# A change to a kernel

A Trainium2 kernel in raw Bass. Each change is traced through the code before it is run; then its result is given, and at the end why.

## The inputs

From the reference program:

~~~python
kernel_name = 'mk_adaln_d1_jaxref_r4_9b581e'
~~~

The reference program's inputs, by name, type and shape:

~~~text
L0_attn_x: float32 [8, 512, 256]
L0_attn_W_qkv: float32 [256, 768]
L0_attn_W_out: float32 [256, 256]
L0_ffn_wqkv: float32 [2, 256, 1536]
L0_ffn_q_scale: float32 [2, 64]
L0_ffn_k_scale: float32 [2, 64]
L0_ffn_wo: float32 [2, 512, 256]
L0_ffn_ln_g: float32 [2, 256]
L0_ffn_ln_b: float32 [2, 256]
L0_ffn_w1: float32 [2, 256, 1364]
L0_ffn_b1: float32 [2, 1364]
L0_ffn_w2: float32 [2, 682, 256]
L0_ffn_b2: float32 [2, 256]
L0_c: float32 [8, 256]
L0_wmod: float32 [256, 1536]
~~~

## The kernel

This version passes the check below. Parts that the changes do not touch are left out, as marked.

~~~python
from contextlib import ExitStack
import concourse.bass as bass
from concourse import mybir
ALU = mybir.AluOpType
ACT = mybir.ActivationFunctionType
AX_X = mybir.AxisListType.X
F32 = mybir.dt.float32
F32R = mybir.dt.float32r
BF16 = mybir.dt.bfloat16
P = 128
NEG = -1e30
EPS = 1e-5
def slopes(heads):
    start = 2.0 ** (-8.0 / heads)
    return [start ** (h + 1) for h in range(heads)]
def adaln_block(nc, x_in, wqkv1_in, wout_in, wqkv2_in, qs_in, ks_in, wo_in, lng_in, lnb_in,
                w1_in, b1_in, w2_in, b2_in, c_in, wmod_in, square_in, aug_in, select_in, rot_in, kscale_in, out):
    B, T, D = x_in.shape
    NT = T // P
    KD = D // P
    H1 = 16
    HD1 = D // H1
    DEPTH, _, W3 = wqkv2_in.shape
    INNER = W3 // 3
    HD2 = qs_in.shape[1]
    H2 = INNER // HD2
    HID = w2_in.shape[1]
    HT = (HID + P - 1) // P
    HREST = HID - (HT - 1) * P
    QK_SCALE = 8.0
    G = 4
    NG1 = H1 // G
    SLOPE = slopes(H1)
    STACK = 64 + aug_in.shape[0]
    RING = 3
    POS_ROW = 64
    with ExitStack() as ctx:
        def sb(name, shape, dt=F32):
            return ctx.enter_context(nc.sbuf_tensor(name, shape, dt))
        per_batch, first = {}, {}
        def sem(name, per=0, before=0):
            s = ctx.enter_context(nc.semaphore(name))
            per_batch[id(s)], first[id(s)] = per, before
            return s
        bank = [ctx.enter_context(nc.psum_tensor(f"bank{n}", [P, 512], F32)) for n in range(8)]
        square = sb("square", [P, 8, P])
        ident = square[:, 0, :]
        down, down_wrap, up, up_wrap = (square[:, n, :] for n in range(4, 8))
        ident_bf = sb("ident_bf", [P, P], BF16)
# ... lines 50 to 73 left out
        mod_dram = nc.dram_tensor("mod_scratch", [B, 6 * D], F32).ap()
        x_res = sb("x_res", [P, NT, D])
        x_ffn = sb("x_ffn", [P, NT, D])
        y = sb("y", [P, NT, D])
        hT = sb("hT", [P, KD, T])
        stats = sb("stats", [P, NT, 2, 6])
        mv = sb("mv", [P, 5, 2])
        wait_word = sb("wait_word", [P, 1])
        zero_one = sb("zero_one", [P, 2])
# ... lines 83 to 86 left out
        neg_max = sb("neg_max", [P, 2, G, NT])
        neg_max2 = sb("neg_max2", [P, 2, NT])
        diag = sb("diag", [P, G, T], BF16)
        ssq = sb("ssq", [P, 2, 2 * H2])
        rnorm = sb("rnorm", [P, 2, 2 * H2])
# ... lines 92 to 101 left out
        def part(a, n, pattern, **kw):
            return scratch[:, a * T:(a + n) * T].rearrange(pattern, **kw)
# ... lines 104 to 109 left out
        diag1 = [diag[:, n, :] for n in range(G)] + [more_diag[:, n, :] for n in range(G)]
# ... lines 111 to 120 left out
        onT2 = part(4, 4, "p (k q) -> p k q", k=H2 // 2)
# ... lines 122 to 139 left out
        VEC = 98
        POOL_SUMS = 2 * NT - NT // 2
        s_vec = sem("vector_step", VEC)
# ... lines 143 to 147 left out
        s_rstd = sem("rstd_ready", 4, before=1)
# ... lines 149 to 153 left out
        s_v = sem("v_projected", 2)
# ... lines 155 to 162 left out
        s_m1 = sem("maximum_taken", H1 * NT)
        s_d1 = sem("diagonal_ready", H1)
        s_t1 = sem("key_scores_ready", H1 * NT)
# ... lines 166 to 176 left out
        s_xT = sem("stream_transposed", DEPTH)
        s_zero = sem("first_column_zeroed", DEPTH)
        s_sT = sem("shifted_ready", DEPTH * KD)
        s_qk2 = sem("qk2_ready", DEPTH * 2 * NT)
        s_vp2 = sem("v2_ready", DEPTH * NT)
        s_sq = sem("squares_ready", DEPTH * 2 * NT)
        s_rt = sem("rotated_parts_ready", DEPTH * 2 * NT)
        s_ss = sem("square_sums_ready", DEPTH * NT)
        s_rsum = sem("rotated_sum_ready", DEPTH * POOL_SUMS)
        s_rn = sem("inverse_norm_ready", DEPTH * NT)
        s_qn = sem("heads_scaled", DEPTH * 2 * NT)
        s_v2 = sem("v2_copied", DEPTH * NT)
        s_tq = sem("pair_transposed", DEPTH * H2)
# ... lines 190 to 193 left out
        s_m2 = sem("local_maximum_taken", DEPTH * 2 * H2)
        s_d2 = sem("local_diagonal_ready", DEPTH * H2)
        s_t2 = sem("local_key_scores_ready", DEPTH * 2 * H2)
# ... lines 197 to 201 left out
        s_oq2 = sem("local_heads_transposed", DEPTH * NT)
        s_on2 = sem("local_heads_normed", DEPTH * NT)
        s_onT2 = sem("local_attn_transposed", DEPTH * 4)
        s_onTc2 = sem("local_attn_features_ready", DEPTH * 4)
        s_p2 = sem("local_attn_out_ready", DEPTH * 2)
        s_x2 = sem("stream_ready", DEPTH * 2)
        s_st = sem("half_stats_ready", DEPTH)
# ... lines 209 to 224 left out
        def at(i, s, k):
            assert k + first[id(s)] >= 1
            return i * per_batch[id(s)] + k + first[id(s)]
        PROJECTIONS = []
        for t in range(NT):
            PROJECTIONS.append((t, "qk"))
            if t >= 1:
                PROJECTIONS.append((t - 1, "v"))
        PROJECTIONS.append((NT - 1, "v"))
        def on_pool(t, n):
            return not (t % 2 and n)
        def pool_sums(l, t, n):
            return l * POOL_SUMS + sum(on_pool(a, b) for a in range(NT) for b in range(2) if (a, b) <= (t, n))
        N_CONST = [0]
        block = ctx.enter_context(nc.Block())
        def load_layer(e, l, what):
            if what == 0:
                e.dma_start(wqkv2[:, :, :], wqkv2_in[l].rearrange("(k p) n -> p k n", p=P)).then_inc(s_lw[0], 16)
            if what == 1:
                e.dma_start(wo[:, :, :], wo_in[l].rearrange("(k p) n -> p k n", p=P)).then_inc(s_lw[1], 16)
            if what == 2:
                e.dma_start(w1[:, :, :], w1_in[l].rearrange("(k p) n -> p k n", p=P)).then_inc(s_lw[2], 16)
            if what == 3:
                e.dma_start(w2[:, 0:HT - 1, :], w2_in[l, 0:(HT - 1) * P, :].rearrange("(k p) n -> p k n", p=P)).then_inc(s_lw[3], 16)
                e.dma_start(w2[0:HREST, HT - 1, :], w2_in[l, (HT - 1) * P:HID, :]).then_inc(s_lw[3], 16)
        @block.sync
        def _(e):
            def c(dst, src, thin=False):
                e.dma_start(dst, src, allow_slow_non_contiguous=thin).then_inc(s_const, 16)
                N_CONST[0] += 16
            c(silu[:, 0, :], c_in)
# ... lines 256 to 317 left out
            for n in range(4):
                e.wait_ge(s_lw[n], per_batch[id(s_lw[n])] * B + (32 if n == 3 else 16))
        @block.gpsimd
        def _(e):
# ... lines 322 to 330 left out
            e.wait_ge(s_cst_dve, 2)
            def power(dst, src, width):
                return e.tensor_tensor(dst, src, half_power[:, 0:width], ALU.pow)
            def fill(dst, word):
                n, a, b = dst.shape
                word = word.rearrange("p (a b) -> p a b", a=1).to_broadcast([n, a, b])
                return e.tensor_tensor(dst, word, word, ALU.mult)
            e.wait_ge(s_var, 1)
            power(rstd[:, :], small[:, 0, :], NT).then_inc(s_rstd, 1)
            e.wait_ge(s_mod_r, 1)
            with e.Fori(0, B) as i:
# ... lines 342 to 344 left out
                e.wait_ge(s_modr, at(i, s_modr, 16))
                e.tensor_tensor(wout_g[:, :, :], wout[:, :, :],
                                mod_row[:, 0:1, :].to_broadcast([P, KD, D]), ALU.mult).then_inc(s_wg, 1)
                e.wait_ge(s_var, at(i, s_var, 1))
                power(rstd[:, :], small[:, 0, :], NT).then_inc(s_rstd, 1)
                for a in range(2):
                    zero = slice(64 - 64 * a, 128 - 64 * a)
                    if a:
                        e.wait_ge(s_klow0, at(i, s_klow0, a))
                    else:
                        e.wait_ge(s_rstd, at(i, s_rstd, 1))
                    fill(k2_low[zero, a::2, :], zero_one[zero, 0:1]).then_inc(s_klow0, 1)
                e.wait_ge(s_klow0, at(i, s_klow0, 2))
                for l in range(DEPTH):
                    e.wait_ge(s_xT, at(i, s_xT, l + 1))
                    fill(hT[:, 1:2, 0:1], zero_one[:, 0:1]).then_inc(s_zero, 1)
                    for t in range(NT):
                        for n in range(2):
                            k = (l * NT + t) * 2 + n
                            dst = (q2, k2)[n]
                            if on_pool(t, n):
                                e.wait_ge(s_rt, at(i, s_rt, k + 1))
                                e.tensor_tensor(dst[:, t, :], rot_c[:, n, :], rot_s[:, n, :], ALU.add).then_inc(s_rsum, 1)
                        e.wait_ge(s_ss, at(i, s_ss, l * NT + t + 1))
                        power(rnorm[:, t % 2, :], ssq[:, t % 2, :], 2 * H2).then_inc(s_rn, 1)
                    e.wait_ge(s_var, at(i, s_var, 2 + l))
                    power(rstd[:, :], small[:, 5, :], NT).then_inc(s_rstd, 1)
                    e.wait_ge(s_y, at(i, s_y, NT * (l + 1)))
                    for n in range(2):
                        e.tensor_tensor(x_ffn[:, 2 * n:2 * n + 2, :], x_ffn[:, 2 * n:2 * n + 2, :],
                                        b2[:, l:l + 1, :].to_broadcast([P, 2, D]), ALU.add).then_inc(s_bias, 1)
                e.wait_ge(s_var, at(i, s_var, 4))
                power(rstd[:, :], small[:, 0, :], NT).then_inc(s_rstd, 1)
                e.wait_ge(s_x3, at(i, s_x3, 2 * DEPTH))
                e.tensor_tensor(x_ffn[:, :, :], x_ffn[:, :, :],
                                mod_row[:, 3:4, :].to_broadcast([P, NT, D]), ALU.mult).then_inc(s_gx, 1)
        @block.scalar
        def _(e):
            e.wait_ge(s_const, N_CONST[0])
            e.activation(silu[:, 1, :], silu[:, 0, :], ACT.Exp, scale=-1.0).then_inc(s_silu_e, 1)
            with e.Fori(0, B) as i:
# ... lines 386 to 390 left out
                def stack_rows(g, which):
                    m = g * G + which
                    e.wait_ge(s_sel, at(i, s_sel, m + 1))
                    if g >= RING:
                        e.wait_ge(s_t1, at(i, s_t1, G * NT * (g - RING + 1)))
                    b = bank[m % 2 if g == 0 else 7]
                    for a in range(2):
                        ins = e.activation((q_ring, k_ring)[which % 2][g % RING][0:POS_ROW, 2 * (which // 2) + a, :],
                                           b[64 * a:64 * a + 64, :], ACT.Copy)
                    ins.then_inc(s_stk, 1)
                def high_part(j):
                    e.wait_ge(s_qk, at(i, s_qk, j + 1))
                    e.activation(high1[:, j, :], bank[4 + j][:, :], ACT.Copy).then_inc(s_high, 1)
# ... lines 404 to 416 left out
                for g in range(NG1):
                    for step, kt in enumerate(reversed(range(NT))):
                        if g * NT + step >= 2:
                            e.wait_ge(s_pv1, at(i, s_pv1, g * NT + step - 1))
                        for h in range(G):
                            n += 1
                            e.wait_ge(s_t1, at(i, s_t1, n))
                            w = (kt + 1) * P
                            e.activation(probs1[:, kt % 2, h, 0:w], bank[2 + (n - 1) % 3][:, 0:w], ACT.Exp,
# ... lines 426 to 431 left out
                for l in range(DEPTH):
                    e.wait_ge(s_xT, at(i, s_xT, l + 1))
                    e.activation(hT[:, 0, :], bank[0][:, :], ACT.Copy).then_inc(s_sT, 1)
                    e.activation(hT[:, 1, 1:T], bank[1][:, 0:T - 1], ACT.Copy).then_inc(s_sT, 1)
                    for t, what in PROJECTIONS:
                        if what == "v":
                            e.wait_ge(s_vp2, at(i, s_vp2, l * NT + t + 1))
                            e.activation(v2[:, t, :], bank[4 + 3 * (t % 2)][:, :], ACT.Copy).then_inc(s_v2, 1)
                            continue
                        if t >= 1:
                            e.wait_ge(s_ss, at(i, s_ss, l * NT + t))
                        for n in range(2):
                            k = (l * NT + t) * 2 + n
                            e.wait_ge(s_qk2, at(i, s_qk2, k + 1))
                            e.activation(sq[:, n, :], bank[2 + n + 3 * (t % 2)][:, :], ACT.Square).then_inc(s_sq, 1)
                    def high2(pair):
                        for n in range(2):
                            e.wait_ge(s_tq, at(i, s_tq, (l * H2 // 2 + pair) * 2 + n + 1))
                            for a in range(2):
                                src = bank[n][64 * a:64 * a + 64, :]
                                own, other = slice(64 * a, 64 * a + 64), slice(64 - 64 * a, 128 - 64 * a)
                                dst = (q2_stack, k2_high)[n]
                                e.activation(dst[own, 2 * pair + a, :], src, ACT.Copy).then_inc(s_hi2, 1)
                                if n == 1:
                                    e.activation(dst[other, 2 * pair + a, :], src, ACT.Copy).then_inc(s_hi2, 1)
                    high2(0)
                    for h in range(H2 + 1):
                        if h >= 1:
# ... lines 460 to 462 left out
                            for n in range(2):
                                e.wait_ge(s_t2, at(i, s_t2, (l * H2 + g) * 2 + n + 1))
                                w = (512, 384)[n]
                                e.activation(probs2[g % 4][:, 512 * n:512 * n + w], bank[4 + n][:, 0:w],
# ... lines 467 to 487 left out
        def _(e):
            e.wait_ge(s_const, N_CONST[0])
            chain = [0]
            def setup_step():
                chain[0] += 1
                return 1
# ... lines 494 to 567 left out
            for t in range(NT):
                e.tensor_scalar(y[:, t, :], y[:, t, :], mv[:, 1 + t, 0:1], rstd[:, t:t + 1],
                                ALU.subtract, ALU.mult).then_inc(s_yn, 1)
            with e.Fori(0, B) as i:
                tally = [0]
                def own_step():
                    tally[0] += 1
                    return 1
                def whole_stats(src, t0=0):
                    for t in range(NT):
                        e.bn_stats(stats[:, t, 0, :], src[:, t, :]).then_inc(s_vec, own_step())
                    e.wait_ge(s_vec, at(i, s_vec, tally[0]))
                    e.memset(wait_word[:, :], 0.0)
                    for t in range(NT):
                        e.bn_aggr(mv[:, 1 + t, :], stats[:, t, 0, :]).then_inc(s_vec, own_step())
                    e.wait_ge(s_vec, at(i, s_vec, tally[0]))
                    e.tensor_scalar(small[:, 0, :], mv[:, 1:1 + NT, 1], EPS, None, ALU.add).then_inc(s_var, 1)
                for j in range(4):
                    e.wait_ge(s_high, at(i, s_high, j + 1))
                    e.tensor_tensor(low1[:, j, :], bank[4 + j][:, :], high1[:, j, :].bitcast(F32),
                                    ALU.subtract).then_inc(s_low, 1)
                def maxima1(g, h):
                    for it in range(NT):
                        n = (g * G + h) * NT + it
                        e.wait_ge(s_s1, at(i, s_s1, n + 1))
                        e.tensor_reduce(neg_max[:, g % 2, h, it:it + 1], bank[n % 2][:, it * P:T], AX_X, ALU.max,
                                        negate=True).then_inc(s_m1, 1)
                    e.wait_ge(s_m1, at(i, s_m1, (g * G + h + 1) * NT))
                    if g >= 2:
                        e.wait_ge(s_t1, at(i, s_t1, G * NT * (g - 1)))
                    for it in range(NT):
                        ins = e.tensor_scalar(diag1[(g * G + h) % 8][:, it * P:(it + 1) * P], ident_bf[:, :],
                                              neg_max[:, g % 2, h, it:it + 1], None, ALU.mult)
                    ins.then_inc(s_d1, 1)
                def heads1(g):
                    e.wait_ge(s_oq1, at(i, s_oq1, g + 1))
                    o = bank[7][:, :].rearrange("p (t h c) -> p t h c", t=NT, h=G)
                    rd = rden[:, 0, 0:NT * G].rearrange("p (t h o) -> p t h o", t=NT, o=1)
                    e.reciprocal(rd, o[:, :, :, HD1:HD1 + 1]).then_inc(s_vec, own_step())
                    e.wait_ge(s_vec, at(i, s_vec, tally[0]))
                    e.tensor_tensor(on1[:, :, g * G * HD1:(g + 1) * G * HD1].rearrange("p t (h c) -> p t h c", h=G),
                                    o[:, :, :, 0:HD1], rd.to_broadcast([P, NT, G, HD1]), ALU.mult).then_inc(s_on1, 1)
                def copy1(g):
                    e.wait_ge(s_pv1, at(i, s_pv1, (g + 1) * NT))
                    e.tensor_copy(oT1[:, g % 2, :], bank[5 + g % 2][:, :]).then_inc(s_o1, 1)
# ... lines 613 to 631 left out
                for t in range(NT):
                    e.scalar_tensor_tensor(x_ffn[:, t, :], x_res[:, t, :], mv[:, 1 + t, 0:1], mod_row[:, 2, :],
                                           ALU.subtract, ALU.mult).then_inc(s_vec, own_step())
                e.wait_ge(s_vec, at(i, s_vec, tally[0]))
                e.wait_ge(s_rstd, at(i, s_rstd, 1))
                for t in range(NT):
                    e.scalar_tensor_tensor(x_ffn[:, t, :], x_ffn[:, t, :], rstd[:, t:t + 1], mod_row[:, 1, :],
                                           ALU.mult, ALU.add).then_inc(s_xf, 1)
                for l in range(DEPTH):
                    sum_done = {}
                    def scaled(t):
                        e.wait_ge(s_rn, at(i, s_rn, l * NT + t + 1))
                        e.wait_ge(s_rsum, at(i, s_rsum, pool_sums(l, t, 1)))
                        if not on_pool(t, 1):
                            e.wait_ge(s_vec, at(i, s_vec, sum_done[t]))
                        for n in range(2):
                            dst = (q2, k2)[n][:, t, :].rearrange("p (h d) -> p h d", h=H2)
                            r = rnorm[:, t % 2, n * H2:(n + 1) * H2].rearrange("p (h o) -> p h o", o=1)
                            e.tensor_tensor(dst, dst, r.to_broadcast([P, H2, HD2]), ALU.mult).then_inc(s_qn, 1)
                    for t in range(NT):
                        for n in range(2):
                            k = (l * NT + t) * 2 + n
                            e.wait_ge(s_qk2, at(i, s_qk2, k + 1))
                            if t >= 1:
                                e.wait_ge(s_rsum, at(i, s_rsum, pool_sums(l, t - 1, n)))
                                if not on_pool(t - 1, n):
                                    e.wait_ge(s_vec, at(i, s_vec, sum_done[t - 1]))
                            src = bank[2 + n + 3 * (t % 2)][:, :].rearrange("p (h a d) -> p h a d", h=H2, a=2)
                            cos = rot[:, l, 2 * n, t, :].rearrange("p (o a d) -> p o a d", o=1, a=2)
# ... lines 661 to 665 left out
                            e.tensor_tensor(rot_s[:, n, :].rearrange(to, h=H2, a=2), src[:, :, ::-1, :],
                                            sin.to_broadcast([P, H2, 2, HD2 // 2]), ALU.mult).then_inc(s_rt, 1)
                            e.tensor_reduce(ssq[:, t % 2, n * H2:(n + 1) * H2],
                                            sq[:, n, :].rearrange("p (h d) -> p h d", h=H2), AX_X, ALU.add).then_inc(s_vec, own_step())
                        e.wait_ge(s_vec, at(i, s_vec, tally[0]))
                        e.tensor_scalar(ssq[:, t % 2, :], ssq[:, t % 2, :], 1e-24, None, ALU.max).then_inc(s_ss, 1)
                        if not on_pool(t, 1):
                            e.tensor_tensor(k2[:, t, :], rot_c[:, 1, :], rot_s[:, 1, :], ALU.add).then_inc(s_vec, own_step())
                            sum_done[t] = tally[0]
                        if t >= 1:
                            scaled(t - 1)
                    scaled(NT - 1)
                    def low2(pair):
                        for n in range(2):
                            for a in range(2):
                                h = 2 * pair + a
                                own, other = slice(64 * a, 64 * a + 64), slice(64 - 64 * a, 128 - 64 * a)
                                e.wait_ge(s_hi2, at(i, s_hi2, (l * H2 // 2 + pair) * 6 + (1 + a if n == 0 else 4 + 2 * a)))
                                high = (q2_stack, k2_high)[n]
                                dst = q2_stack[other, h, :] if n == 0 else k2_low[own, h, :]
                                e.tensor_tensor(dst, bank[n][own, :], high[own, h, :].bitcast(F32),
                                                ALU.subtract).then_inc(s_lo2, 1)
                    def maxima2(h):
                        for n in range(2):
                            k = (l * H2 + h) * 2 + n
                            e.wait_ge(s_s2, at(i, s_s2, k + 1))
                            e.tensor_reduce(neg_max2[:, h % 2, 2 * n:2 * n + 2],
                                            bank[2 + n][:, :].rearrange("p (t k) -> p t k", t=2), AX_X, ALU.max,
                                            negate=True).then_inc(s_m2, 1)
                        e.wait_ge(s_m2, at(i, s_m2, (l * H2 + h + 1) * 2))
                        if h >= G:
                            e.wait_ge(s_t2, at(i, s_t2, (l * H2 + h - G + 1) * 2))
                        for it in range(NT):
                            ins = e.tensor_scalar(diag[:, h % G, it * P:(it + 1) * P], ident_bf[:, :],
                                                  neg_max2[:, h % 2, it:it + 1], None, ALU.mult)
                        ins.then_inc(s_d2, 1)
                    def copy2(pair):
                        k = l * H2 // 2 + pair
                        e.wait_ge(s_pv2, at(i, s_pv2, k + 1))
                        e.tensor_copy(oT2[:, pair, :], bank[6][:, :]).then_inc(s_o2, 1)
                        if pair % 2:
                            e.tensor_copy(denT2[:, pair // 2, :], bank[7][:, :]).then_inc(s_dn, 1)
# ... lines 708 to 715 left out
                    for n in range(2):
                        e.wait_ge(s_dT, at(i, s_dT, l * 2 + n + 1))
                        e.reciprocal(rden[:, n, :].rearrange("p (k o) -> p k o", o=1),
                                     bank[n][:, :].rearrange("p (k c) -> p k c", c=32)[:, :, 0:1]).then_inc(s_vec, own_step())
                    e.wait_ge(s_vec, at(i, s_vec, tally[0]))
                    for it in range(NT):
                        e.wait_ge(s_oq2, at(i, s_oq2, l * NT + it + 1))
                        r = rden[:, it // 2, (it % 2) * H2:(it % 2 + 1) * H2].rearrange("p (h o) -> p h o", o=1)
                        e.tensor_tensor(on2[:, it, :].rearrange("p (h d) -> p h d", h=H2),
                                        bank[2 + it][:, :].rearrange("p (h d) -> p h d", h=H2),
                                        r.to_broadcast([P, H2, HD2]), ALU.mult).then_inc(s_on2, 1)
                    for k in (1, 3):
                        e.wait_ge(s_onT2, at(i, s_onT2, l * 4 + k + 1))
                        e.wait_ge(s_onTc2, at(i, s_onTc2, l * 4 + k))
                        e.tensor_copy(onT2[:, k, :], bank[(6, 7, 0, 1)[k]][:, :]).then_inc(s_onTc2, 1)
                    for n in range(2):
                        e.wait_ge(s_p2, at(i, s_p2, l * 2 + n + 1))
                        e.tensor_tensor(x_ffn[:, 2 * n:2 * n + 2, :], bank[2 + n][:, :].rearrange("p (t f) -> p t f", t=2),
                                        x_ffn[:, 2 * n:2 * n + 2, :], ALU.add).then_inc(s_x2, 1)
                    e.wait_ge(s_x2, at(i, s_x2, l * 2 + 2))
                    for t in range(NT):
                        for a in range(2):
                            e.bn_stats(stats[:, t, a, :], x_ffn[:, t, a * P:(a + 1) * P]).then_inc(s_vec, own_step())
                    e.wait_ge(s_vec, at(i, s_vec, tally[0]))
                    e.memset(wait_word[:, :], 0.0)
                    for t in range(NT):
                        e.bn_aggr(mv1[:, t, :], stats[:, t, 0, :]).then_inc(s_vec, own_step())
                    for t in range(NT):
                        ins = e.bn_aggr(mv[:, 1 + t, :], stats[:, t, 1, :])
# ... lines 745 to 747 left out
                    mean2, var2, delta, mean, quarter, var = (small[:, n, :] for n in (0, 1, 2, 3, 4, 5))
                    e.tensor_tensor(delta, moved[:, :, 0], mv1[:, :, 0], ALU.subtract).then_inc(s_vec, own_step())
                    e.tensor_tensor(mean2, moved[:, :, 0], mv1[:, :, 0], ALU.add).then_inc(s_vec, own_step())
                    e.tensor_tensor(var2, moved[:, :, 1], mv1[:, :, 1], ALU.add).then_inc(s_vec, own_step())
                    e.wait_ge(s_vec, at(i, s_vec, tally[0]))
                    e.tensor_scalar(mean, mean2, 0.5, None, ALU.mult).then_inc(s_vec, own_step())
                    e.tensor_scalar(var2, var2, 0.5, EPS, ALU.mult, ALU.add).then_inc(s_vec, own_step())
                    e.scalar_tensor_tensor(quarter, delta, 0.25, delta, ALU.mult, ALU.mult).then_inc(s_vec, own_step())
                    e.wait_ge(s_vec, at(i, s_vec, tally[0]))
                    e.tensor_tensor(var, quarter, var2, ALU.add).then_inc(s_var, 1)
                    e.wait_ge(s_rstd, at(i, s_rstd, 2 + l))
                    e.tensor_copy(shift_up[:, 0, 0:NT], rstd[:, :]).then_inc(s_vec, own_step())
                    e.tensor_tensor(shift_up[:, 1, 0:NT], rstd[:, :], mean, ALU.mult).then_inc(s_vec, own_step())
                    e.wait_ge(s_vec, at(i, s_vec, tally[0]))
                    e.tensor_copy(shift_up[:, 1, NT:NT + 1], shift_up[:, 1, 0:1]).then_inc(s_up, 1)
                    for t in range(NT):
# ... lines 764 to 794 left out
        def _(e):
# ... lines 796 to 808 left out
            with e.Fori(0, B) as i:
# ... lines 810 to 814 left out
                def project1(j):
                    col = (j % 2) * D + (j // 2) * P
                    for k in range(KD):
                        ins = e.matmul(bank[4 + j][:, :], wqkv1[:, k, col:col + P], hT[:, k, :],
                                       start=(k == 0), stop=(k == KD - 1))
                    ins.then_inc(s_qk, 1)
                def stack_rows(g, which):
                    m = g * G + which
                    rows = slice(64 * (g % 2) + 32 * (which // 2), 64 * (g % 2) + 32 * (which // 2) + 32)
                    j, n = 2 * (g // 2) + which % 2, which % 2
                    e.wait_ge(s_low, at(i, s_low, 4 if g == 1 else 2 * (g // 2) + 2))
                    if m == 2 or m == 3:
                        e.wait_ge(s_stk, at(i, s_stk, m - 1))
                    elif g:
                        e.wait_ge(s_stk, at(i, s_stk, m))
                        if g == RING and which >= 2:
                            e.wait_ge(s_on1, at(i, s_on1, 1))
                    b = bank[m % 2 if g == 0 else 7]
                    e.matmul(b[:, :], select[rows, 2 * n, :], high1[rows, j, :], start=True, stop=False)
                    e.matmul(b[:, :], select[rows, 2 * n + 1, :], low1[rows, j, :], start=False,
                             stop=True).then_inc(s_sel, 1)
                def scores1(g, h, it):
                    q, k = q_ring[g % RING], k_ring[g % RING]
                    n = (g * G + h) * NT + it
                    if g == 0 and h == 0 and it == 0:
                        e.wait_ge(s_stk, at(i, s_stk, G))
                        e.wait_ge(s_aug, at(i, s_aug, 16 * 2 * RING))
                    elif it == 0:
                        e.wait_ge(s_stk, at(i, s_stk, g * G + h // 2 * 2 + 2))
                    if n >= 2:
                        e.wait_ge(s_m1, at(i, s_m1, n - 1))
                    b = bank[n % 2]
                    e.matmul(b[:, it * P:T], q[0:STACK, h, it * P:(it + 1) * P],
                             k[0:STACK, h, it * P:T], start=True, stop=False, skip_group_check=True)
                    e.matmul(b[:, it * P:(it + 1) * P], ident_bf[:, :], low_bf[:, :], start=False, stop=True,
                             skip_group_check=True).then_inc(s_s1, 1)
                def key_scores1(g, kt, h):
                    q, k, slot = q_ring[g % RING], k_ring[g % RING], (g * G + h) % 8
                    n = (g * NT + NT - 1 - kt) * G + h
                    if n >= 3:
                        e.wait_ge(s_e1, at(i, s_e1, n - 2))
                    elif n == 0:
                        e.wait_ge(s_v1, at(i, s_v1, 2))
                        e.wait_ge(s_low, at(i, s_low, 4))
                    e.wait_ge(s_d1, at(i, s_d1, g * G + h + 1))
                    b, w = bank[2 + n % 3], (kt + 1) * P
                    e.matmul(b[:, 0:w], k[0:STACK, h, kt * P:w], q[0:STACK, h, 0:w],
                             start=True, stop=False, skip_group_check=True)
                    e.matmul(b[:, 0:w], ones_bf[:, :], diag1[slot][:, 0:w], start=False, stop=False,
                             skip_group_check=True)
                    e.matmul(b[:, kt * P:w], ident_bf[:, :], upp_bf[:, :], start=False, stop=True,
                             skip_group_check=True).then_inc(s_t1, 1)
                def values1(g, kt):
                    w = (kt + 1) * P
                    e.wait_ge(s_e1, at(i, s_e1, (g * NT + NT - kt) * G))
                    if kt == NT - 1 and g >= 2:
                        e.wait_ge(s_o1, at(i, s_o1, g - 1))
                    if kt == NT - 1 and g == 0:
                        e.wait_ge(s_v1one, at(i, s_v1one, 1))
                    for h in range(G):
                        ins = e.matmul(bank[5 + g % 2][32 * h:32 * h + 32, 0:w], v1[:, kt, g * G + h, :],
                                       probs1[:, kt % 2, h, 0:w], start=(kt == NT - 1), stop=(kt == 0),
                                       skip_group_check=True)
                    ins.then_inc(s_pv1, 1)
                def back1(g):
                    e.wait_ge(s_o1, at(i, s_o1, g + 1))
                    e.wait_ge(s_stk, at(i, s_stk, min(G * NG1, (g + 3) * G + 2)))
                    if g >= 1:
                        e.wait_ge(s_on1, at(i, s_on1, g))
                    for it in range(NT):
                        ins = e.transpose(bank[7][:, it * P:(it + 1) * P], oT1[:, g % 2, it * P:(it + 1) * P], ident)
                    ins.then_inc(s_oq1, 1)
# ... lines 887 to 889 left out
                for t in range(NT):
# ... lines 891 to 893 left out
                    if t % 2:
                        ins.then_inc(s_v, 1)
                e.wait_ge(s_x3, at(i, s_x3, 0))
                for j in (2, 3):
# ... lines 898 to 903 left out
                        if it == 1:
                            stack_rows(1, h)
                for g in range(NG1):
                    for step in range(NT):
                        kt = NT - 1 - step
                        for h in range(G):
                            key_scores1(g, kt, h)
                            if g + 1 < NG1:
                                scores1(g + 1, step, h)
                            if h == 1 and g + 2 < NG1:
                                stack_rows(g + 2, step)
                            if h == 1 and step == 1 and g:
# ... lines 916 to 921 left out
                back1(NG1 - 1)
                e.wait_ge(s_on1, at(i, s_on1, NG1))
                for t in range(NT):
                    for k in range(KD):
# ... lines 926 to 935 left out
                for l in range(DEPTH):
# ... lines 937 to 959 left out
                    def turn_pair(pair):
                        for n, src in enumerate((q2, k2)):
                            if pair == 0:
                                e.wait_ge(s_qn, at(i, s_qn, (l + 1) * NT * 2))
                            else:
                                e.wait_ge(s_lo2, at(i, s_lo2, (l * H2 // 2 + pair - 1) * 4 + 2 * n + 2))
                            for t in range(NT):
                                ins = e.transpose(bank[n][:, t * P:(t + 1) * P], src[:, t, pair * P:(pair + 1) * P], ident)
                            ins.then_inc(s_tq, 1)
# ... lines 969 to 1047 left out
                        for k in range(H2 // 2):
                            ins = e.transpose(bank[2 + it][:, k * P:(k + 1) * P], oT2[:, k, it * P:(it + 1) * P], ident)
                        ins.then_inc(s_oq2, 1)
                    e.wait_ge(s_on2, at(i, s_on2, (l + 1) * NT))
                    for k in range(4):
                        for it in range(NT):
                            ins = e.transpose(bank[(6, 7, 0, 1)[k]][:, it * P:(it + 1) * P],
                                              on2[:, it, k * P:(k + 1) * P], ident)
                        ins.then_inc(s_onT2, 1)
                    e.wait_ge(s_onTc2, at(i, s_onTc2, (l + 1) * 4))
                    e.wait_ge(s_lw[1], at(i, s_lw[1], 16 * (l + 1)))
                    for t in range(NT):
                        for k in range(4):
# ... lines 1061 to 1099 left out
_INS = ['L0_attn_x', 'L0_attn_W_qkv', 'L0_attn_W_out', 'L0_ffn_wqkv', 'L0_ffn_q_scale', 'L0_ffn_k_scale',
# ... lines 1101 to 1106 left out
    square = np.stack([
        row == col,
        np.where(col < row, NEG, 0.0),
        np.where(col > row, NEG, 0.0),
        np.full((P, P), NEG),
        col == row + 1,
# ... lines 1113 to 1131 left out
    heads = 16
# ... lines 1133 to 1141 left out
    power = (tt - f(tokens // 2)) / f(window // 2)
# ... lines 1143 to 1149 left out
def kernel(**inputs):
# ... lines 1151 to 1158 left out
    for name, value in data:
        a = _np.ascontiguousarray(value)
        arrays[f"in_{name}_dram"] = a
        args.append(nc.dram_tensor(f"in_{name}_dram", a.shape, _mybir.dt.from_np(a.dtype), kind="ExternalInput").ap())
    out = nc.dram_tensor("out_0_dram", (batch, tokens, dim), _mybir.dt.float32, kind="ExternalOutput").ap()
# ... lines 1164 to 1167 left out
~~~

## The check

Each version is built for the chip and then run in the instruction-level simulator with its race detector on. The run must end, and the outputs must be finite and agree with the reference within bounds. A version can fail by a data race, a semaphore race, a deadlock, NaN or inf, wrong values, a read of memory that it has not written, or a refusal by the build. The simulator fills memory that was never written with NaN and refuses most reads of bytes that still belong to an earlier tile.

## Change 1, to the kernel above

~~~diff
--- before.py
+++ after.py
@@ -181,9 +181,9 @@
         s_vp2 = sem("v2_ready", DEPTH * NT)
         s_sq = sem("squares_ready", DEPTH * 2 * NT)
         s_rt = sem("rotated_parts_ready", DEPTH * 2 * NT)
-        s_ss = sem("square_sums_ready", DEPTH * NT)
+        s_ss = sem("square_sums_ready", DEPTH * 2 * NT)
         s_rsum = sem("rotated_sum_ready", DEPTH * POOL_SUMS)
-        s_rn = sem("inverse_norm_ready", DEPTH * NT)
+        s_rn = sem("inverse_norm_ready", DEPTH * 2 * NT)
         s_qn = sem("heads_scaled", DEPTH * 2 * NT)
         s_v2 = sem("v2_copied", DEPTH * NT)
         s_tq = sem("pair_transposed", DEPTH * H2)
@@ -202,7 +202,8 @@
         s_oq2 = sem("local_heads_transposed", DEPTH * NT)
         s_on2 = sem("local_heads_normed", DEPTH * NT)
         s_onT2 = sem("local_attn_transposed", DEPTH * 4)
-        s_onTc2 = sem("local_attn_features_ready", DEPTH * 4)
+        s_onTc2 = sem("local_attn_features_ready", DEPTH * 2)
+        s_onTd2 = sem("local_attn_features_too", DEPTH * 2)
         s_p2 = sem("local_attn_out_ready", DEPTH * 2)
         s_x2 = sem("stream_ready", DEPTH * 2)
         s_st = sem("half_stats_ready", DEPTH)
@@ -226,6 +227,8 @@
             assert k + first[id(s)] >= 1
             return i * per_batch[id(s)] + k + first[id(s)]
         PROJECTIONS = []
+        SPREAD = [(2, 2, 1, 1), (1, 1, 1, 1), (1, 1, 1, 1), (1, 1, 0, 0)]
+        assert sum(map(sum, SPREAD)) == G * NT
         for t in range(NT):
             PROJECTIONS.append((t, "qk"))
             if t >= 1:
@@ -335,6 +338,10 @@
                 n, a, b = dst.shape
                 word = word.rearrange("p (a b) -> p a b", a=1).to_broadcast([n, a, b])
                 return e.tensor_tensor(dst, word, word, ALU.mult)
+            def diagonal(dst, values):
+                return e.tensor_tensor(dst.rearrange("p (t c) -> p t c", t=NT),
+                                       square[:, 0:1, :].to_broadcast([P, NT, P]),
+                                       values.rearrange("p (t o) -> p t o", o=1).to_broadcast([P, NT, P]), ALU.mult)
             e.wait_ge(s_var, 1)
             power(rstd[:, :], small[:, 0, :], NT).then_inc(s_rstd, 1)
             e.wait_ge(s_mod_r, 1)
@@ -345,19 +352,28 @@
                 e.wait_ge(s_modr, at(i, s_modr, 16))
                 e.tensor_tensor(wout_g[:, :, :], wout[:, :, :],
                                 mod_row[:, 0:1, :].to_broadcast([P, KD, D]), ALU.mult).then_inc(s_wg, 1)
+                for g in range(NG1):
+                    for h in range(G):
+                        e.wait_ge(s_m1, at(i, s_m1, (g * G + h + 1) * NT))
+                        if g >= 2:
+                            e.wait_ge(s_t1, at(i, s_t1, G * NT * (g - 1)))
+                        diagonal(diag1[(g * G + h) % 8], neg_max[:, g % 2, h, :]).then_inc(s_d1, 1)
                 e.wait_ge(s_var, at(i, s_var, 1))
                 power(rstd[:, :], small[:, 0, :], NT).then_inc(s_rstd, 1)
+                e.wait_ge(s_v, at(i, s_v, 2))
+                fill(hT[:, 1:2, 0:1], zero_one[:, 0:1]).then_inc(s_zero, 1)
                 for a in range(2):
                     zero = slice(64 - 64 * a, 128 - 64 * a)
                     if a:
                         e.wait_ge(s_klow0, at(i, s_klow0, a))
                     else:
-                        e.wait_ge(s_rstd, at(i, s_rstd, 1))
+                        e.wait_ge(s_zero, at(i, s_zero, 1))
                     fill(k2_low[zero, a::2, :], zero_one[zero, 0:1]).then_inc(s_klow0, 1)
                 e.wait_ge(s_klow0, at(i, s_klow0, 2))
                 for l in range(DEPTH):
-                    e.wait_ge(s_xT, at(i, s_xT, l + 1))
-                    fill(hT[:, 1:2, 0:1], zero_one[:, 0:1]).then_inc(s_zero, 1)
+                    if l:
+                        e.wait_ge(s_xT, at(i, s_xT, l + 1))
+                        fill(hT[:, 1:2, 0:1], zero_one[:, 0:1]).then_inc(s_zero, 1)
                     for t in range(NT):
                         for n in range(2):
                             k = (l * NT + t) * 2 + n
@@ -365,8 +381,9 @@
                             if on_pool(t, n):
                                 e.wait_ge(s_rt, at(i, s_rt, k + 1))
                                 e.tensor_tensor(dst[:, t, :], rot_c[:, n, :], rot_s[:, n, :], ALU.add).then_inc(s_rsum, 1)
-                        e.wait_ge(s_ss, at(i, s_ss, l * NT + t + 1))
-                        power(rnorm[:, t % 2, :], ssq[:, t % 2, :], 2 * H2).then_inc(s_rn, 1)
+                            e.wait_ge(s_ss, at(i, s_ss, k + 1))
+                            heads = slice(n * H2, (n + 1) * H2)
+                            power(rnorm[:, t % 2, heads], ssq[:, t % 2, heads], H2).then_inc(s_rn, 1)
                     e.wait_ge(s_var, at(i, s_var, 2 + l))
                     power(rstd[:, :], small[:, 5, :], NT).then_inc(s_rstd, 1)
                     e.wait_ge(s_y, at(i, s_y, NT * (l + 1)))
@@ -438,10 +455,10 @@
                             e.wait_ge(s_vp2, at(i, s_vp2, l * NT + t + 1))
                             e.activation(v2[:, t, :], bank[4 + 3 * (t % 2)][:, :], ACT.Copy).then_inc(s_v2, 1)
                             continue
-                        if t >= 1:
-                            e.wait_ge(s_ss, at(i, s_ss, l * NT + t))
                         for n in range(2):
                             k = (l * NT + t) * 2 + n
+                            if t >= 1:
+                                e.wait_ge(s_ss, at(i, s_ss, k - 1))
                             e.wait_ge(s_qk2, at(i, s_qk2, k + 1))
                             e.activation(sq[:, n, :], bank[2 + n + 3 * (t % 2)][:, :], ACT.Square).then_inc(s_sq, 1)
                     def high2(pair):
@@ -592,13 +609,6 @@
                         e.wait_ge(s_s1, at(i, s_s1, n + 1))
                         e.tensor_reduce(neg_max[:, g % 2, h, it:it + 1], bank[n % 2][:, it * P:T], AX_X, ALU.max,
                                         negate=True).then_inc(s_m1, 1)
-                    e.wait_ge(s_m1, at(i, s_m1, (g * G + h + 1) * NT))
-                    if g >= 2:
-                        e.wait_ge(s_t1, at(i, s_t1, G * NT * (g - 1)))
-                    for it in range(NT):
-                        ins = e.tensor_scalar(diag1[(g * G + h) % 8][:, it * P:(it + 1) * P], ident_bf[:, :],
-                                              neg_max[:, g % 2, h, it:it + 1], None, ALU.mult)
-                    ins.then_inc(s_d1, 1)
                 def heads1(g):
                     e.wait_ge(s_oq1, at(i, s_oq1, g + 1))
                     o = bank[7][:, :].rearrange("p (t h c) -> p t h c", t=NT, h=G)
@@ -640,11 +650,11 @@
                 for l in range(DEPTH):
                     sum_done = {}
                     def scaled(t):
-                        e.wait_ge(s_rn, at(i, s_rn, l * NT + t + 1))
-                        e.wait_ge(s_rsum, at(i, s_rsum, pool_sums(l, t, 1)))
-                        if not on_pool(t, 1):
-                            e.wait_ge(s_vec, at(i, s_vec, sum_done[t]))
                         for n in range(2):
+                            e.wait_ge(s_rn, at(i, s_rn, (l * NT + t) * 2 + n + 1))
+                            e.wait_ge(s_rsum, at(i, s_rsum, pool_sums(l, t, n)))
+                            if not on_pool(t, n):
+                                e.wait_ge(s_vec, at(i, s_vec, sum_done[t]))
                             dst = (q2, k2)[n][:, t, :].rearrange("p (h d) -> p h d", h=H2)
                             r = rnorm[:, t % 2, n * H2:(n + 1) * H2].rearrange("p (h o) -> p h o", o=1)
                             e.tensor_tensor(dst, dst, r.to_broadcast([P, H2, HD2]), ALU.mult).then_inc(s_qn, 1)
@@ -667,8 +677,10 @@
                                             sin.to_broadcast([P, H2, 2, HD2 // 2]), ALU.mult).then_inc(s_rt, 1)
                             e.tensor_reduce(ssq[:, t % 2, n * H2:(n + 1) * H2],
                                             sq[:, n, :].rearrange("p (h d) -> p h d", h=H2), AX_X, ALU.add).then_inc(s_vec, own_step())
-                        e.wait_ge(s_vec, at(i, s_vec, tally[0]))
-                        e.tensor_scalar(ssq[:, t % 2, :], ssq[:, t % 2, :], 1e-24, None, ALU.max).then_inc(s_ss, 1)
+                            e.wait_ge(s_vec, at(i, s_vec, tally[0]))
+                            heads = slice(n * H2, (n + 1) * H2)
+                            e.tensor_scalar(ssq[:, t % 2, heads], ssq[:, t % 2, heads], 1e-24, None,
+                                            ALU.max).then_inc(s_ss, 1)
                         if not on_pool(t, 1):
                             e.tensor_tensor(k2[:, t, :], rot_c[:, 1, :], rot_s[:, 1, :], ALU.add).then_inc(s_vec, own_step())
                             sum_done[t] = tally[0]
@@ -692,13 +704,6 @@
                             e.tensor_reduce(neg_max2[:, h % 2, 2 * n:2 * n + 2],
                                             bank[2 + n][:, :].rearrange("p (t k) -> p t k", t=2), AX_X, ALU.max,
                                             negate=True).then_inc(s_m2, 1)
-                        e.wait_ge(s_m2, at(i, s_m2, (l * H2 + h + 1) * 2))
-                        if h >= G:
-                            e.wait_ge(s_t2, at(i, s_t2, (l * H2 + h - G + 1) * 2))
-                        for it in range(NT):
-                            ins = e.tensor_scalar(diag[:, h % G, it * P:(it + 1) * P], ident_bf[:, :],
-                                                  neg_max2[:, h % 2, it:it + 1], None, ALU.mult)
-                        ins.then_inc(s_d2, 1)
                     def copy2(pair):
                         k = l * H2 // 2 + pair
                         e.wait_ge(s_pv2, at(i, s_pv2, k + 1))
@@ -726,16 +731,15 @@
                                         r.to_broadcast([P, H2, HD2]), ALU.mult).then_inc(s_on2, 1)
                     for k in (1, 3):
                         e.wait_ge(s_onT2, at(i, s_onT2, l * 4 + k + 1))
-                        e.wait_ge(s_onTc2, at(i, s_onTc2, l * 4 + k))
-                        e.tensor_copy(onT2[:, k, :], bank[(6, 7, 0, 1)[k]][:, :]).then_inc(s_onTc2, 1)
+                        e.tensor_copy(onT2[:, k, :], bank[(6, 7, 0, 1)[k]][:, :]).then_inc(s_onTd2, 1)
                     for n in range(2):
                         e.wait_ge(s_p2, at(i, s_p2, l * 2 + n + 1))
                         e.tensor_tensor(x_ffn[:, 2 * n:2 * n + 2, :], bank[2 + n][:, :].rearrange("p (t f) -> p t f", t=2),
                                         x_ffn[:, 2 * n:2 * n + 2, :], ALU.add).then_inc(s_x2, 1)
-                    e.wait_ge(s_x2, at(i, s_x2, l * 2 + 2))
-                    for t in range(NT):
-                        for a in range(2):
-                            e.bn_stats(stats[:, t, a, :], x_ffn[:, t, a * P:(a + 1) * P]).then_inc(s_vec, own_step())
+                        e.wait_ge(s_x2, at(i, s_x2, l * 2 + n + 1))
+                        for t in (2 * n, 2 * n + 1):
+                            for a in range(2):
+                                e.bn_stats(stats[:, t, a, :], x_ffn[:, t, a * P:(a + 1) * P]).then_inc(s_vec, own_step())
                     e.wait_ge(s_vec, at(i, s_vec, tally[0]))
                     e.memset(wait_word[:, :], 0.0)
                     for t in range(NT):
@@ -904,12 +908,14 @@
                         if it == 1:
                             stack_rows(1, h)
                 for g in range(NG1):
+                    unit = 0
                     for step in range(NT):
                         kt = NT - 1 - step
                         for h in range(G):
                             key_scores1(g, kt, h)
-                            if g + 1 < NG1:
-                                scores1(g + 1, step, h)
+                            for _ in range(SPREAD[step][h] if g + 1 < NG1 else 0):
+                                scores1(g + 1, unit // NT, unit % NT)
+                                unit += 1
                             if h == 1 and g + 2 < NG1:
                                 stack_rows(g + 2, step)
                             if h == 1 and step == 1 and g:
@@ -1048,13 +1054,15 @@
                         for k in range(H2 // 2):
                             ins = e.transpose(bank[2 + it][:, k * P:(k + 1) * P], oT2[:, k, it * P:(it + 1) * P], ident)
                         ins.then_inc(s_oq2, 1)
-                    e.wait_ge(s_on2, at(i, s_on2, (l + 1) * NT))
-                    for k in range(4):
-                        for it in range(NT):
+                    for it in range(NT):
+                        e.wait_ge(s_on2, at(i, s_on2, l * NT + it + 1))
+                        for k in range(4):
                             ins = e.transpose(bank[(6, 7, 0, 1)[k]][:, it * P:(it + 1) * P],
                                               on2[:, it, k * P:(k + 1) * P], ident)
-                        ins.then_inc(s_onT2, 1)
-                    e.wait_ge(s_onTc2, at(i, s_onTc2, (l + 1) * 4))
+                            if it == NT - 1:
+                                ins.then_inc(s_onT2, 1)
+                    e.wait_ge(s_onTc2, at(i, s_onTc2, (l + 1) * 2))
+                    e.wait_ge(s_onTd2, at(i, s_onTd2, (l + 1) * 2))
                     e.wait_ge(s_lw[1], at(i, s_lw[1], 16 * (l + 1)))
                     for t in range(NT):
                         for k in range(4):
~~~

### Trace

1. The diff, hunk by hunk.
 - Semaphores: `s_ss` and `s_rn` go from DEPTH*NT to DEPTH*2*NT. `s_onTc2` goes from DEPTH*4 to DEPTH*2, and `s_onTd2` is new with DEPTH*2.
 - `SPREAD`: a 4x4 table, asserted to sum to G*NT.
 - Pool: a helper `diagonal` (fp32 `square[:, 0:1, :]`, fp32 `neg_max`, bf16 `diag1`); a loop of 16 diagonals incrementing `s_d1`; the first `hT` zeroing moved up behind `s_v`; a `k2_low` fill now behind `s_zero`; `power` on `rnorm` split per half n.
 - Scalar: the `s_ss` wait moves into the n loop as `k - 1`.
 - Vector: diagonal code removed from `maxima1` and from `maxima2`; `scaled` waits per n; the `ssq` clamp per n; the `s_onTc2` wait removed and its increment turned into `s_onTd2`; `bn_stats` follows each half of `x_ffn`.
 - PE: `scores1` paced by `SPREAD`; transposes of `on2` looped it-outer; two waits, `s_onTc2` and `s_onTd2`.

2. `SPREAD` sums: 6 + 4 + 4 + 2 = 16 = G*NT, so the assertion holds. The old loop called `scores1(g + 1, step, h)` with step as head. The new one uses unit // 4 as head and unit % 4 as `it`, so n still runs in sequence and every `s_s1` count is met in order.

3. `diagonal` operands. `diag1[slot]` is [128, 512], viewed as [128, 4, 128]. The identity is [128, 1, 128] broadcast to [128, 4, 128]. `neg_max[:, g % 2, h, :]` is [128, 4], viewed as [128, 4, 1] and broadcast. All three are SBUF, so the PSUM ban on GpSimd is not touched. The product is one value or zero, rounded to bf16 as before.

4. Does Vector overwrite `neg_max` while Pool still reads it? Slot g % 2 is written again by `maxima1(g + 2, h)`, which waits for `s_s1` of group g+2. PE issues `scores1(g + 2, ...)` after `key_scores1(g + 1, 3, 0)`, which holds `e.wait_ge(s_d1, at(i, s_d1, g * G + h + 1))`, that is 4(g+1)+1 for it. Pool's group g diagonals number at most 4g+4, so they have completed. In the other direction Pool waits `s_m1` at (g*G+h+1)*NT, for example 4 for the first head and 64 for the last. The `s_t1` wait moved along with the write, so a slot reused at g = 2 waits for 16 key scores. The attention-1 diagonals are ordered.

5. The moved zeroing. The first fill waits `s_v` at 2, whose increments come at t = 1 and t = 3 of the projections printed around `if t % 2: ins.then_inc(s_v, 1)`. The fill writes `hT[:, 1, 0]`, while Scalar writes `hT[:, 1, 1:T]`, disjoint columns. In l = 1 the `s_xT` wait remains. `s_zero` still gets DEPTH increments. The lines that read `hT` for attention 1 are partly omitted.

6. The `ssq` split. At k = (l*NT + t)*2 + n Vector increments `s_ss` to k+1 and Pool waits k+1: values 1, 2 at t = 0 and 7, 8 at t = 3 of l = 0; the last with l = 1 is 16 if DEPTH is 2. Scalar overwrites `sq[:, n, :]` for k after `s_ss` reaches k-1, the clamp for k-2, which follows the reduction reading that buffer. `rnorm` and `ssq` slot t % 2 return at t+2; `scaled(t)`, with its `s_rn` wait for both halves, runs on Vector in iteration t+1. `own_step` calls are neither added nor removed, so VEC = 98 still fits.

7. `scaled` for n = 0 waits `pool_sums(l, t, 0)`. `on_pool(t, 0)` is always true, since `not (t % 2 and 0)` is True. For n = 1 with odd t, `sum_done[t]` exists, being set before the call in iteration t+1, or before `scaled(NT - 1)` for t = 3. This closes.

8. The `on2` transposes. Four increments of `s_onT2` remain, at it = 3 for k = 0..3. Banks 0 and 1 are read by `reciprocal` into `rden`, which precedes the first `on2` write on Vector behind an `s_vec` wait, so `s_on2` at 1 covers it. These transposes do not accumulate, so interleaving banks is harmless.

9. `bn_stats` per half: each half waits `s_x2` at l*2+n+1, after its own add. Still 8 steps on `s_vec`.

10. The `maxima2` removal. The removed block held the wait on `s_m2`, the wait on `s_t2` for h >= G, the four writes into `diag[:, h % G, ...]` from `neg_max2`, and `ins.then_inc(s_d2, 1)`. Who writes the local diagonals now? Pool's `for l in range(DEPTH)` contains the zeroing, rotated sums, `power`, `rstd` and bias. The only `diagonal(...)` call is `diagonal(diag1[(g * G + h) % 8], neg_max[:, g % 2, h, :]).then_inc(s_d1, 1)`. No hunk adds a use of `neg_max2` or an increment of `s_d2`.

11. Could an unprinted line increment `s_d2`? It is declared `sem("local_diagonal_ready", DEPTH * H2)`. The passing code called `maxima2` once per head, H2 per layer, one increment each: exactly DEPTH*H2 per batch, leaving no other producer. Could such a line have been added by the diff in an omitted region? Offsets answer: the Scalar hunk is -438/+455 with equal sizes and the next is -592/+609, both 17, so nothing changed between; all other changes are shown. After the change `s_d2` stays at 0.

12. What waits for it? `key_scores2` is left out, so its wait line is not visible. In the passing code Vector's write of `diag` and PE's read of it as a matmul operand need an order across engines, and `s_d2` is the only semaphore incremented at that write. The Scalar loop visibly needs `s_t2` at (l*H2+g)*2+n+1, which PE gives after the local key scores. With `s_d2` at 0 PE stops at the first local head in batch 0, `s_t2` never reaches 1, Scalar stops at its probability step, and Vector stops later in `copy2` on `s_pv2`. Were there no such wait, `diag` would hold attention-1 maxima: finite but unrelated, a softmax offset that could still mostly cancel or overflow.

13. `s_onTc2`: Scalar's copies for k = 0 and 2 lie in omitted lines and are unchanged. Formerly Vector's k = 1 wait needed 1 and k = 3 needed 3, so the two engines alternated. If Scalar's k = 2 copy waits for 2, only one increment precedes it and it stops as well. That line is not printed, so it is only a second reason for the same kind of end.

14. `SPREAD` pacing against Vector order: at step 1, h = 0 unit 6 waits for `s_m1` through unit 4, in `maxima1(g + 1, 1)`. If Vector runs `heads1` before that, while `back1` comes at step 1, h = 1, a cycle would arise. The order of those calls on Vector is omitted, so this stays open; it too would be a hang.

15. Weighing. Attention 1, the norms and the transposes trace clean where printed. The certain fact is that the only producer of `s_d2`, and of the local `diag`, is gone with no replacement. The forecast is a stall at the first local key scores, on every schedule, before any output is written. Wrong values are the lesser alternative if the unseen consumer has no wait.

Verdict before the run: it deadlocks (chance of passing: 3 in 100).

### Result

The version deadlocked.

~~~text
DeadlockException: Deadlock detected!
simulate(): machine quiescent with 8 timeline(s) still parked — deadlock:
  The program has branches, so an instruction said to be still to come may never run.
  Core 0: PE is stuck at I-3531 (EventSemaphore, just before kernel.py:1001): local_diagonal_ready (Sem162) is 0 and must be >= 1. Nothing found on this core adds to it.
  Core 0: DVE is stuck at I-1862 (TensorReduce, kernel.py:704): local_scores_ready (Sem160) is 4 and must be >= 5. PE I-3501 (Matmult, kernel.py:987) adds 1 on each pass of its loop, and PE is stuck in that loop at I-3531; 31 more instructions would add to it.
  Core 0: ACT is stuck at I-903 (Activation, kernel.py:483): local_key_scores_ready (Sem163) is 0 and must be >= 1. PE I-3538 (Matmult, kernel.py:1010) would add 1, but comes 7 instructions after I-3531, where PE is stuck; 31 more instructions would add to it.
  Core 0: SP is stuck at I-134 (DMACopy, kernel.py:247): local_attn_out_ready (Sem174) is 0 and must be >= 2. PE I-3899 (Matmult, kernel.py:1069) would add 1, but comes 304 instructions after I-3531, where PE is stuck; 3 more instructions would add to it.
  Core 0: PL is stuck at I-364 (TensorTensor, kernel.py:336): variance_ready (Sem114) is 2 and must be >= 3. DVE I-1657 (TensorScalarPtr, kernel.py:601) adds 1 on each pass of its loop, and DVE is stuck in that loop at I-1862; 3 more instructions would ad
~~~

## Trying a fix

Steps 10 to 12 found this: PE at I-3531 needs `local_diagonal_ready` at 1, nothing adds to it, and DVE's 4 of 5 and ACT's 0 of 1 follow. Pool must produce the local diagonals, as it does for attention 1; that keeps the move off Vector.

~~~diff
--- before.py
+++ after.py
@@ -385,4 +385,9 @@
                             heads = slice(n * H2, (n + 1) * H2)
                             power(rnorm[:, t % 2, heads], ssq[:, t % 2, heads], H2).then_inc(s_rn, 1)
+                    for h in range(H2):
+                        e.wait_ge(s_m2, at(i, s_m2, (l * H2 + h + 1) * 2))
+                        if h >= G:
+                            e.wait_ge(s_t2, at(i, s_t2, (l * H2 + h - G + 1) * 2))
+                        diagonal(diag[:, h % G, :], neg_max2[:, h % 2, :]).then_inc(s_d2, 1)
                     e.wait_ge(s_var, at(i, s_var, 2 + l))
                     power(rstd[:, :], small[:, 5, :], NT).then_inc(s_rstd, 1)
~~~

Pool now adds H2 counts per layer, the declared DEPTH * H2. The `s_m2` and `s_t2` waits guard its input and the reused `diag` slot. DVE's 4 shows PE reaches the `s_d2` wait before scoring a third head, so `neg_max2` is likely read before `h + 2` overwrites it. The risk is a later fault that the stall hid, above all an unprinted Scalar wait on the halved `s_onTc2`. Chance of passing: 85 in 100.

The patched version passed the check.

The run confirms that the missing producer was the whole fault and that no later one was hidden behind the stall; the patched version was not run on a chip. The patch cures the fault and gives up no printed part of the change. Restoring the block in `maxima2` would be another place, but would return the local diagonals to Vector. The forecast's words on Scalar's `s_onTc2` waits guess at left-out lines; the pass shows only that none blocks.

## Why change 1 failed

The rule that decides the case is that a wait needs an increment that can reach it. It comes from the code and the message. Before the change, the block in `maxima2` wrote the local `diag` and incremented `s_d2` once per head and layer, so each wait had its producer. The Trainium skill on debugging hangs lists unsatisfiable semaphore waits as a cause of hangs, so a chip would stall too (not run).

The trace in hindsight. The verdict before the run was right. Step 10 decided it, and step 11 excluded another producer by the hunk offsets (17 and 17). One clause of step 12 is false: "Vector stops later in `copy2` on `s_pv2`". DVE stopped earlier, at the TensorReduce of `maxima2(2)` with n = 0. Step 12 inferred PE's `s_d2` wait from the left-out `key_scores2`; the message shows it.

Steps 13 and 14 left doubts resting on unprinted lines, the Scalar `s_onTc2` wait and the order of `heads1`. The patched version adds only the Pool loop, keeps both places, and ends, so neither hangs there. One inference of step 13 does not hold: "so the two engines alternated". Vector's old waits for 1 and 3 did not keep Scalar's k = 2 copy behind Vector's k = 1 copy.

To carry over. When a change deletes or moves a `then_inc`, look at every wait that remains on its semaphore and check that the increments left can still bring it to its count. If several blocks were removed, check each one's semaphore.
